# Recurrent state of the small LSTMs: second column block kept in its PSUM half order, with SBUF-to-SBUF DMAs supplying the recurrent matmul operand

A Trainium2 kernel in raw Bass, reviewed for correctness before it was run.

## The reference

~~~python
import numpy as np
import jax
import jax.numpy as jnp
def _softmax(x, axis=-1):
    return jax.nn.softmax(x, axis=axis)
def _gelu(x):
    return jax.nn.gelu(x, approximate=True)
def _silu(x):
    return jax.nn.silu(x)
def _sigmoid(x):
    return jax.nn.sigmoid(x)
def _layernorm(x, axis=-1, eps=1e-05):
    m = jnp.mean(x, axis=axis, keepdims=True)
    v = jnp.var(x, axis=axis, keepdims=True)
    return (x - m) / jnp.sqrt(v + eps)
def _scatter_add(tgt, idx, src, axis=0):
    return tgt.at[idx].add(src)
def _segment_sum(src, seg, n):
    return jax.ops.segment_sum(src, seg, n)
kernel_name = 'mk_rec_standalone_d1_rec_r8_b161b8'
def setup_inputs(seed: int=0):
    np.random.seed(seed)
    _w = jnp.asarray
    def _rec_inputs():
        import jax
        import jax.numpy as jnp
        _rk = jax.random.key(seed)
        r_goby_idx = jax.random.randint(jax.random.fold_in(_rk, 1), (2048,), 0, 100, jnp.int32)
        r_is_indel = jax.random.randint(jax.random.fold_in(_rk, 2), (2048,), 0, 2, jnp.int32)
        r_matches_ref = jax.random.randint(jax.random.fold_in(_rk, 3), (2048,), 0, 2, jnp.int32)
        r_from_seq = jax.random.randint(jax.random.fold_in(_rk, 4), (2048, 64), 0, 85, jnp.int32)
        r_to_seq = jax.random.randint(jax.random.fold_in(_rk, 5), (2048, 64), 0, 85, jnp.int32)
        r_count_fwd = jax.random.randint(jax.random.fold_in(_rk, 6), (2048,), 28, 99994, jnp.int32)
        r_count_rev = jax.random.randint(jax.random.fold_in(_rk, 7), (2048,), 22, 12498, jnp.int32)
        r_nwf_numbers = jax.random.randint(jax.random.fold_in(_rk, 8), (11, 2048, 32), 0, 100, jnp.int32)
        r_nwf_freqs = jax.random.randint(jax.random.fold_in(_rk, 9), (11, 2048, 32), 0, 1000, jnp.int32)
        return (r_goby_idx, r_is_indel, r_matches_ref, r_from_seq, r_to_seq, r_count_fwd, r_count_rev, r_nwf_numbers, r_nwf_freqs)
    r_goby_idx, r_is_indel, r_matches_ref, r_from_seq, r_to_seq, r_count_fwd, r_count_rev, r_nwf_numbers, r_nwf_freqs = _rec_inputs()
    def _L0_rec_setup():
        import jax, jax.numpy as jnp
        import numpy as np
        B = 512
        LS = 64
        LN = 32
        FM = [0, 0, 1, 1, 2, 2, 3, 3, 4, 5, 5]
        def lstm_last(x, Wx, Wh, b):
            Bs, H = (x.shape[0], Wh.shape[0])
            def step(carry, xt):
                h, c = carry
                g = xt @ Wx + h @ Wh + b
                i, f, gg, o = jnp.split(g, 4, axis=-1)
                c = jax.nn.sigmoid(f) * c + jax.nn.sigmoid(i) * jnp.tanh(gg)
                h = jax.nn.sigmoid(o) * jnp.tanh(c)
                return ((h, c), None)
            init = (jnp.zeros((Bs, H), x.dtype), jnp.zeros((Bs, H), x.dtype))
            (h, _), _ = jax.lax.scan(step, init, jnp.swapaxes(x, 0, 1))
            return h
        key = jax.random.key(seed)
        ks = jax.random.split(key, 24)
        s = 0.1
        inp = {}
        inp['goby_idx'] = jax.random.randint(ks[0], (B,), 0, 100)
        inp['is_indel'] = jax.random.randint(ks[1], (B,), 0, 2)
        inp['matches_ref'] = jax.random.randint(ks[2], (B,), 0, 2)
        inp['from_seq'] = jax.random.randint(ks[3], (B, LS), 0, 85)
        inp['to_seq'] = jax.random.randint(ks[4], (B, LS), 0, 85)
        inp['count_fwd'] = jax.random.randint(ks[5], (B,), 0, 12500)
        inp['count_rev'] = jax.random.randint(ks[6], (B,), 0, 12500)
        inp['nwf_numbers'] = jax.random.randint(ks[7], (11, B, LN), 0, 100)
        inp['nwf_freqs'] = jax.random.randint(ks[8], (11, B, LN), 0, 1000)
        inp['goby_emb'] = jax.random.normal(ks[9], (100, 4)) * s
        inp['bool_emb'] = jax.random.normal(ks[10], (2, 2)) * s
        inp['count_emb'] = jax.random.normal(ks[11], (12500, 5)) * s
        inp['base_emb'] = jax.random.normal(ks[12], (85, 6)) * s
        inp['seq_Wx'] = jax.random.normal(ks[13], (6, 256)) * s
        inp['seq_Wh'] = jax.random.normal(ks[14], (64, 256)) * s
        inp['seq_b'] = jnp.zeros((256,))
        inp['nwf_num_emb'] = jax.random.normal(ks[15], (6, 1000, 4)) * s
        inp['nwf_freq_emb'] = jax.random.normal(ks[16], (6, 1000, 4)) * s
        inp['nwf_Wx'] = jax.random.normal(ks[17], (6, 8, 32)) * s
        inp['nwf_Wh'] = jax.random.normal(ks[18], (6, 8, 32)) * s
        inp['nwf_b'] = jnp.zeros((6, 32))
        inp['reduce_W'] = jax.random.normal(ks[19], (234, 64)) * s
        inp['reduce_b'] = jnp.zeros((64,))
        return inp
    _L0_rec_all = _L0_rec_setup()
    _L0_rec_in = {k: v for k, v in _L0_rec_all.items() if k in ('goby_emb', 'bool_emb', 'count_emb', 'base_emb', 'seq_Wx', 'seq_Wh', 'seq_b', 'nwf_num_emb', 'nwf_freq_emb', 'nwf_Wx', 'nwf_Wh', 'nwf_b', 'reduce_W', 'reduce_b')}
    del _L0_rec_all
    return {'r_goby_idx': r_goby_idx, 'r_is_indel': r_is_indel, 'r_matches_ref': r_matches_ref, 'r_from_seq': r_from_seq, 'r_to_seq': r_to_seq, 'r_count_fwd': r_count_fwd, 'r_count_rev': r_count_rev, 'r_nwf_numbers': r_nwf_numbers, 'r_nwf_freqs': r_nwf_freqs, 'L0_rec_goby_emb': _L0_rec_in['goby_emb'], 'L0_rec_bool_emb': _L0_rec_in['bool_emb'], 'L0_rec_count_emb': _L0_rec_in['count_emb'], 'L0_rec_base_emb': _L0_rec_in['base_emb'], 'L0_rec_seq_Wx': _L0_rec_in['seq_Wx'], 'L0_rec_seq_Wh': _L0_rec_in['seq_Wh'], 'L0_rec_seq_b': _L0_rec_in['seq_b'], 'L0_rec_nwf_num_emb': _L0_rec_in['nwf_num_emb'], 'L0_rec_nwf_freq_emb': _L0_rec_in['nwf_freq_emb'], 'L0_rec_nwf_Wx': _L0_rec_in['nwf_Wx'], 'L0_rec_nwf_Wh': _L0_rec_in['nwf_Wh'], 'L0_rec_nwf_b': _L0_rec_in['nwf_b'], 'L0_rec_reduce_W': _L0_rec_in['reduce_W'], 'L0_rec_reduce_b': _L0_rec_in['reduce_b']}
def reference(r_goby_idx, r_is_indel, r_matches_ref, r_from_seq, r_to_seq, r_count_fwd, r_count_rev, r_nwf_numbers, r_nwf_freqs, L0_rec_goby_emb, L0_rec_bool_emb, L0_rec_count_emb, L0_rec_base_emb, L0_rec_seq_Wx, L0_rec_seq_Wh, L0_rec_seq_b, L0_rec_nwf_num_emb, L0_rec_nwf_freq_emb, L0_rec_nwf_Wx, L0_rec_nwf_Wh, L0_rec_nwf_b, L0_rec_reduce_W, L0_rec_reduce_b):
    import jax
    import jax.numpy as jnp
    def _L0_rec_ref(goby_emb, bool_emb, count_emb, base_emb, seq_Wx, seq_Wh, seq_b, nwf_num_emb, nwf_freq_emb, nwf_Wx, nwf_Wh, nwf_b, reduce_W, reduce_b, goby_idx, is_indel, matches_ref, from_seq, to_seq, count_fwd, count_rev, nwf_numbers, nwf_freqs):
        import jax, jax.numpy as jnp
        import numpy as np
        B = 512
        LS = 64
        LN = 32
        FM = [0, 0, 1, 1, 2, 2, 3, 3, 4, 5, 5]
        def lstm_last(x, Wx, Wh, b):
            Bs, H = (x.shape[0], Wh.shape[0])
            def step(carry, xt):
                h, c = carry
                g = xt @ Wx + h @ Wh + b
                i, f, gg, o = jnp.split(g, 4, axis=-1)
                c = jax.nn.sigmoid(f) * c + jax.nn.sigmoid(i) * jnp.tanh(gg)
                h = jax.nn.sigmoid(o) * jnp.tanh(c)
                return ((h, c), None)
            init = (jnp.zeros((Bs, H), x.dtype), jnp.zeros((Bs, H), x.dtype))
            (h, _), _ = jax.lax.scan(step, init, jnp.swapaxes(x, 0, 1))
            return h
        fm = jnp.array(FM)
        m_from = lstm_last(base_emb[from_seq], seq_Wx, seq_Wh, seq_b)
        m_to = lstm_last(base_emb[to_seq], seq_Wx, seq_Wh, seq_b)
        def enc(ne, fe, Wx, Wh, b, nums, fr):
            x = jnp.concatenate([ne[nums], fe[fr]], axis=-1)
            return lstm_last(x, Wx, Wh, b)
        nwf = jax.vmap(enc)(nwf_num_emb[fm], nwf_freq_emb[fm], nwf_Wx[fm], nwf_Wh[fm], nwf_b[fm], nwf_numbers, nwf_freqs)
        nwf = jnp.swapaxes(nwf, 0, 1).reshape(goby_idx.shape[0], 11 * 8)
        feats = jnp.concatenate([goby_emb[goby_idx], bool_emb[is_indel], bool_emb[matches_ref], m_from, m_to, count_emb[count_fwd], count_emb[count_rev], nwf], axis=-1)
        return jax.nn.relu(feats @ reduce_W + reduce_b)
    y = _L0_rec_ref(L0_rec_goby_emb, L0_rec_bool_emb, L0_rec_count_emb, L0_rec_base_emb, L0_rec_seq_Wx, L0_rec_seq_Wh, L0_rec_seq_b, L0_rec_nwf_num_emb, L0_rec_nwf_freq_emb, L0_rec_nwf_Wx, L0_rec_nwf_Wh, L0_rec_nwf_b, L0_rec_reduce_W, L0_rec_reduce_b, r_goby_idx, r_is_indel, r_matches_ref, r_from_seq, r_to_seq, r_count_fwd, r_count_rev, r_nwf_numbers, r_nwf_freqs)
    return y
_drawn_inputs = setup_inputs
def setup_inputs(seed=0):
    import zlib
    import numpy as np
    out = dict(_drawn_inputs(seed))
    spreads = {'L0_rec_seq_b': (0.0, 0.1), 'L0_rec_nwf_b': (0.0, 0.1), 'L0_rec_reduce_b': (0.0, 0.1)}
    factors = {}
    for name, (base, spread) in spreads.items():
        noise = np.random.default_rng([zlib.crc32(name.encode()), seed]).standard_normal(out[name].shape)
        drawn = base * np.exp(spread * noise) if base else spread * noise
        out[name] = jnp.asarray(drawn.astype(out[name].dtype))
    for name, factor in factors.items():
        out[name] = (out[name] * factor).astype(out[name].dtype)
    return out
~~~

## The kernel before

This version passed the check below.

Parts that the change does not touch are left out, as marked.

~~~python
from contextlib import ExitStack
from itertools import zip_longest
import numpy as np
import concourse.bass as bass
from concourse import mybir
F32 = mybir.dt.float32
BF16 = mybir.dt.bfloat16
I32 = mybir.dt.int32
I16 = mybir.dt.int16
U8 = mybir.dt.uint8
ALU = mybir.AluOpType
ACT = mybir.ActivationFunctionType
P = 128
B = 2048
SLOTS = B // P
LANES = P
SEQ_T, NWF_T = 64, 32
TOK_ROWS = 96
SEQ_H, SEQ_E, VOCAB = 64, 6, 85
NWF_H, NWF_E, NWF_ROWS = 8, 8, 1000
FEATURES = 11
COLS = FEATURES * LANES
SETS = [(0, 2), (2, 2), (4, 2), (6, 2), (8, 1), (9, 2)]
NSETS = len(SETS)
OUT = 64
CH = 512
CELLS = []
# ... lines 28 to 33 left out
NCELLS = len(CELLS)
NUMBER = {x: n for n, x in enumerate(CELLS)}
PARTS = [((0, 512, ((0, 0, 256), (1, 256, 256))), (512, 512, ((2, 0, 256), (3, 256, 256)))),
         ((1152, 256, ((5, 0, 256),)), (1024, 128, ((4, 0, 128),)))]
GATES = [(2, ACT.Tanh), (0, ACT.Sigmoid), (1, ACT.Sigmoid), (3, ACT.Sigmoid)]
FORGET = 2
PAIRS = []
# ... lines 41 to 45 left out
NPAIRS = len(PAIRS)
ALL_PAIRS = NPAIRS * NWF_T
SET_LAST = [max(j for j, pair in enumerate(PAIRS) if pair[0][1] == m) for m in range(NSETS)]
STORED = [[0, 1, 2, 3, 5, 4], [4, 0, 1, 2, 3, 5]]
# ... lines 50 to 54 left out
PAIRS_AT = [[] for _ in CELLS]
SETS_AT = [[] for _ in CELLS]
# ... lines 57 to 65 left out
AHEAD, X_RING = 2, 3
LOW_RING, HIGH_RING, HOT_RING, KEPT_RING = 4, 5, 2, 4
# ... lines 68 to 71 left out
LAST = NCELLS - 1
LAST_SEQ = NUMBER["seq", SEQ_T - 1, 1]
USES = [("sx", _s) for _s in range(AHEAD)]
# ... lines 75 to 85 left out
USE = {x: n for n, x in enumerate(USES)}
LOW_BASE, LOW_BITS = 128.0, 0x4300
HIGH_BASE, HIGH_BITS = 128.0, 0x4300
SMALL_DIMS = 19
REST = FEATURES * NWF_H + SMALL_DIMS
X_ROWS = 9 * SEQ_E
C_ID, C_RED, C_DIAG, C_LOW, C_HIGH, C_SEQ, C_XP, C_ALL = 0, 128, 192, 256, 257, 258, 259, 262
# ... lines 93 to 95 left out
def build(nc, goby_idx, is_indel, matches_ref, from_seq, to_seq, count_fwd, count_rev, numbers, freqs,
# ... lines 97 to 99 left out
    with ctx:
        def sb(name, shape, dt, stack=ctx):
            return stack.enter_context(nc.sbuf_tensor(name, shape, dt))
        def sem(name):
            return ctx.enter_context(nc.semaphore(name))
        low_dram = nc.dram_tensor("low_digits", [NWF_T, 2 * FEATURES, 4, CH], BF16, kind="Internal").ap()
        high_dram = nc.dram_tensor("high_digits", [NWF_T, FEATURES, 4, 2, CH], U8, kind="Internal").ap()
        tok_dram = nc.dram_tensor("seq_tokens", [SEQ_T, SLOTS // 2, 2, 2, LANES], BF16, kind="Internal").ap()
        h_dram = nc.dram_tensor("last_h", [SLOTS, NWF_H, COLS], F32, kind="Internal").ap()
# ... lines 109 to 129 left out
        NT = 2 * NSETS + 1
# ... lines 131 to 133 left out
        XB = 4 * SEQ_H
# ... lines 135 to 141 left out
        tp = [prep.enter_context(nc.psum_tensor(f"tp{n}", [P, 4, LANES], BF16)) for n in range(4)]
# ... lines 143 to 158 left out
        PASSES = [(0, "seq"), (1, "seq"), (2, "low"), (2, "high"), (3, "low"), (3, "high")]
        GROUPS = [2] * 2 + [FEATURES] * 4
        STORES = [2] * 2 + [4, 8] * 2
# ... lines 162 to 174 left out
        def store_pass(sp, n):
# ... lines 176 to 182 left out
            else:
                for r in range(4):
                    rows = half[32 * r:32 * r + 32, :]
                    if kind == "low":
                        sp.dma_start(low_dram[:, FEATURES * (k - 2):FEATURES * (k - 1), r, :],
                                     rows.rearrange("p (u c) -> p u c", c=CH)).then_inc(s_stored[n % 2], 16)
                        continue
                    whole, one, pairs = (0, 10, 0) if k == 2 else (1, 0, 6)
# ... lines 191 to 217 left out
        late_dmas.append((seq_out_w[:, :], reduce_W[8:136, :]))
        def gather_small(pool, places):
            for n, s in places:
                table = (goby_emb, bool_emb, bool_emb, count_emb, count_emb)[n]
# ... lines 222 to 225 left out
        SMALL = [(n, s) for n in range(5) for s in range(SLOTS)]
        EARLY = 36
        LATE = 4
        with nc.Block() as block:
            @block.sync
            def _(sp):
                for n, src in enumerate((goby_idx, is_indel, matches_ref, count_fwd, count_rev)):
                    sp.dma_start(few_in[:, n, :], src.rearrange("(b s) -> b s", s=SLOTS)).then_inc(s_few, 16)
                for k, src in enumerate((from_seq, to_seq)):
                    sp.dma_start(seq_in[k][:, :], src.rearrange("(b s) t -> b (s t)", s=SLOTS)).then_inc(s_in[k], 16)
                sp.dma_start(cst[:, :], consts).then_inc(s_cst, 16)
                for k, src in enumerate((numbers, freqs)):
                    sp.dma_start(nwf_in[k][:, :].rearrange("p (j c) -> p j c", j=FEATURES),
                                 src.rearrange("j (b s) t -> b j (s t)", s=SLOTS)).then_inc(s_in[2 + k], 16)
# ... lines 240 to 256 left out
            def _(act):
                for n, (k, kind) in enumerate(PASSES):
                    if n >= 2:
                        act.wait_ge(s_stored[n % 2], 16 * stores_before(n))
                    for grp in range(GROUPS[n]):
                        at = groups_before[n] + grp
                        act.wait_ge(s_turned, at + 1)
                        nc.scalar.copy(turned_at(n, grp), tp[at % 4][:, :, :]).then_inc(s_evicted, 1)
            @block.gpsimd
            def _(pool):
                nc.gpsimd.memset(small_rows[:, :, :], 0.0).then_inc(s_small_set, 1)
                pool.wait_ge(s_small_set, 1)
                nc.gpsimd.memset(small_rows[:, :, 18:19], 1.0).then_inc(s_small_set, 1)
                pool.wait_ge(s_small_set, 2)
                pool.wait_ge(s_few_idx, 1)
                gather_small(pool, SMALL[:EARLY])
            @block.vector
            def _(dve):
# ... lines 275 to 281 left out
                nc.vector.memset(xb_f[:, :], 0.0).then_inc(s_zero, 1)
                def in_range(near, wrap, src, rows):
                    link(nc.vector.tensor_scalar(near, src, float(-rows), float(rows - 1), ALU.max, ALU.min))
                    link(nc.vector.tensor_scalar(wrap, near, 0.0, float(rows), ALU.is_lt, ALU.mult))
                    link(nc.vector.tensor_tensor(near, near, wrap, ALU.add))
                dve.wait_ge(s_few, 16 * 5)
                for n, rows in enumerate((100, 2, 2, 12500, 12500)):
                    in_range(few_f[:, n, :], few_idx[:, n, :], few_in[:, n, :], rows)
                nc.vector.tensor_copy(few_idx[:, :, :], few_f[:, :, :]).then_inc(s_few_idx, 1)
                dve.wait_ge(s_cst, 16)
                link(nc.vector.tensor_copy(ident_bf[:, :], cst[:, C_ID:C_ID + P]))
                for n, (k, kind) in enumerate(PASSES):
                    w = SLOTS * SEQ_T if k < 2 else nidx
                    if kind != "high":
                        dve.wait_ge(s_in[k], 16)
                        in_range(near[:, 0:w], wrap[:, 0:w], seq_in[k][:, :] if k < 2 else nwf_in[k - 2][:, :],
                                 VOCAB if k < 2 else NWF_ROWS)
                    if n >= 2:
                        dve.wait_ge(s_turned, groups_before[n - 1])
                    if kind == "seq":
                        last = nc.vector.tensor_copy(dig[n % 2][:, 0:w], near[:, 0:w])
                    else:
                        if kind == "low":
                            digit = (127, LOW_BITS, ALU.bitwise_and, ALU.bitwise_or)
                        else:
                            digit = (7, HIGH_BITS, ALU.logical_shift_right, ALU.bitwise_or)
                        last = nc.vector.tensor_scalar(dig[n % 2][:, 0:w].bitcast(I16), near[:, 0:w], *digit)
                    last.then_inc(s_digits, 1)
                    dve.wait_ge(s_digits, n + 1)
                def in_parts(parts, left, rest):
# ... lines 312 to 326 left out
                for cols, mask in ((slice(0, XB), C_XP),):
                    link(nc.vector.tensor_scalar(xb_s[:, cols], xb_p[:, 0, cols], cst[:, mask:mask + 1], None, ALU.mult))
                    link(nc.vector.scalar_tensor_tensor(out=xb_t[:, cols], in0=xb_p[:, 1, cols],
                                                        scalar=cst[:, mask + 1:mask + 2], in1=xb_s[:, cols],
                                                        op0=ALU.mult, op1=ALU.add))
                    link(nc.vector.scalar_tensor_tensor(out=xb_s[:, cols], in0=xb_p[:, 2, cols],
                                                        scalar=cst[:, mask + 2:mask + 3], in1=xb_t[:, cols],
                                                        op0=ALU.mult, op1=ALU.add))
                nc.vector.tensor_copy(seq_wx[:, :, :].rearrange("p g u -> p (g u)"), xb_s[:, 0:4 * SEQ_H])
            @block.tensor
            def _(pe):
                for n in range(len(PASSES)):
                    pe.wait_ge(s_digits, n + 1)
                    for grp in range(GROUPS[n]):
                        at = groups_before[n] + grp
                        if at >= 4:
                            pe.wait_ge(s_evicted, at - 3)
                        for q in range(4):
                            block_at = (4 * grp + q) * P
                            last = nc.tensor.transpose(tp[at % 4][:, q, :], dig[n % 2][:, block_at:block_at + P],
                                                       ident_bf[:, :])
                        last.then_inc(s_turned, 1)
        prep.close()
        work = ExitStack()
        seq_h = sb("seq_h", [P, 2, 2, CH], F32, work)
        nwf_h = [sb(f"nwf_h{k}", [P, p[1] + q[1]], F32, work) for k, (p, q) in enumerate(PARTS)]
        seq_c = sb("seq_c", [P, 2, 2 * CH], F32, work)
        nwf_c = [sb(f"nwf_c{k}", [P, p[1] + q[1]], F32, work) for k, (p, q) in enumerate(PARTS)]
        nwf_x = sb("nwf_x", [P, 2, COLS], F32, work)
        seq_x = sb("seq_x", [P, X_RING, 2, CH], BF16, work)
        tok = sb("tok", [TOK_ROWS, 2, 4 * CH], BF16, work)
        seq_hot = sb("seq_hot", [TOK_ROWS, 2, 4 * CH], BF16, work)
        low = sb("low", [P, LOW_RING, 2, 4 * CH], BF16, work)
        high = sb("high", [P, HIGH_RING, 2, CH], U8, work)
        hot = sb("hot", [P, HOT_RING, 2, 4 * CH], BF16, work)
        kept = sb("kept", [P, KEPT_RING, 2, CH], F32, work)
        gates = {g: sb(f"gate{g}", [P, 2, 2 * CH], F32, work) for g in (0, 1, 3)}
        ig = sb("ig", [P, 2, 2 * CH], F32, work)
        tanh_c = sb("tanh_c", [P, 2, 2 * CH], F32, work)
        end = low[:, :, :, :].rearrange("p a b c -> p (a b c)").bitcast(F32)
        y_at, rest_at = 4 * LANES, 4 * LANES + SLOTS * OUT
        small = end[:, 0:y_at]
        y = end[:, y_at:rest_at].rearrange("b (s o) -> b s o", s=SLOTS)
        rest = end[0:REST, rest_at:rest_at + B].rearrange("k (s b) -> k s b", s=SLOTS)
        ab = [work.enter_context(nc.psum_tensor(f"ab{n}", [P, 2, CH], F32)) for n in range(2)]
        f_ps = work.enter_context(nc.psum_tensor("f_ps", [P, 2, CH], F32))
        e_ps = work.enter_context(nc.psum_tensor("e_ps", [P, 2, CH], F32))
        tok_here = [sem(f"tok_here{n}") for n in range(2)]
        seq_hot_ready = sem("seq_hot_ready")
        ab_ready = sem("ab_ready")
        ab_done = sem("ab_done")
        f_ready = sem("f_ready")
        f_done = sem("f_done")
        low_here = [sem(f"low_here{n}") for n in range(LOW_RING)]
        high_here = [sem(f"high_here{n}") for n in range(HIGH_RING)]
        hot_ready = sem("hot_ready")
        looked_up = sem("looked_up")
        kept_ready = sem("kept_ready")
        ig_ready = sem("ig_ready")
        c_scaled = sem("c_scaled")
        c_ready = sem("c_ready")
        tanh_ready = sem("tanh_ready")
        h_ready = sem("h_ready")
        state_set = sem("state_set")
        nwf_w_ready = sem("nwf_w_ready")
        h_in_dram = [sem(f"h_in_dram{c}") for c in range(2)]
        rest_here = sem("rest_here")
        y_summed = sem("y_summed")
        y_ready = sem("y_ready")
        y_stored = sem("y_stored")
        def widths(n):
            kind, _, k = CELLS[n]
            return (CH, CH) if kind == "seq" else (PARTS[k][0][1], PARTS[k][1][1])
        def flat(bank):
            return bank[:, :, :].rearrange("p b c -> p (b c)")
        def in_sbuf(n):
            return slice(0, sum(widths(n)))
        def in_psum(n):
            wp, wq = widths(n)
            return slice(CH - wp, CH + wq)
        def h_of(n):
            kind, _, k = CELLS[n]
            return seq_h[:, k, :, :].rearrange("p b c -> p (b c)") if kind == "seq" else nwf_h[k][:, :]
        def c_of(n):
            kind, _, k = CELLS[n]
            return seq_c[:, k, :] if kind == "seq" else nwf_c[k][:, :]
        def begin_use(pe, what):
            at_least(pe, ab_done, USE[what] - 1)
            return ab[USE[what] % 2]
        def ab_is_done(eng, what):
            at_least(eng, ab_done, USE[what] + 1)
        def load_tokens(sp, s):
            step, k = divmod(s, 2)
            at_least(sp, seq_hot_ready, s - 1)
            sp.dma_start(tok[:, s % 2, :],
                         tok_dram[step:step + 1, 4 * k:4 * k + 4, :, :, :].rearrange("t h z o l -> t (h z o l)")
                         .to_broadcast([TOK_ROWS, 4 * CH])).then_inc(tok_here[s % 2], 16)
        def seq_compare(dve, s):
            at_least(dve, tok_here[s % 2], 16 * (s // 2 + 1))
            if s >= 2:
                at_least(dve, ab_ready, USE["sx", s - 2] + 1)
            nc.vector.tensor_scalar(seq_hot[:, s % 2, :], tok[:, s % 2, :], cst[0:TOK_ROWS, C_SEQ:C_SEQ + 1], None,
                                    ALU.is_equal).then_inc(seq_hot_ready, 1)
        def seq_lookup(pe, s):
            at_least(pe, seq_hot_ready, s + 1)
            to = begin_use(pe, ("sx", s))
            view = seq_hot[:, s % 2, :].rearrange("p (q h z l) -> p q h z l", q=2, h=2, z=2)
            for q in range(2):
                for z in range(2):
                    for c in range(2):
                        last = nc.tensor.matmul(to[64 * z + 32 * c:64 * z + 32 * c + 32, q, :],
                                                seq_tab[0:TOK_ROWS, 32 * c:32 * c + 32], view[:, q, :, z, :],
                                                start=True, stop=True)
            last.then_inc(ab_ready, 1)
        def seq_store_x(act, s):
            act.wait_ge(ab_ready, USE["sx", s] + 1)
            nc.scalar.copy(seq_x[:, s % X_RING, :, :], ab[USE["sx", s] % 2][:, :, :]).then_inc(ab_done, 1)
        def load_pair(sp, p):
            step, j = divmod(p, NPAIRS)
            k = stored_pair(j)
            at_least(sp, hot_ready, p - LOW_RING + 1)
            sp.dma_start(low[:, p % LOW_RING, :, :],
                         low_dram[step:step + 1, 2 * k:2 * k + 2, :, :].rearrange("t u r c -> t u (r c)")
                         .to_broadcast([P, 2, 4 * CH])).then_inc(low_here[p % LOW_RING], 16)
            at_least(sp, kept_ready, p - HIGH_RING + 1)
            for g in range(4):
                sp.dma_start(high[32 * g:32 * g + 32, p % HIGH_RING, :, :].rearrange("p u c -> p (u c)"),
                             high_dram[step, k, g:g + 1, :, :].rearrange("g u c -> g (u c)")
                             .to_broadcast([32, 2 * CH])).then_inc(high_here[p % HIGH_RING], 16)
        def compare_pair(dve, p):
            at_least(dve, low_here[p % LOW_RING], 16 * (p // LOW_RING + 1))
            at_least(dve, looked_up, p - HOT_RING + 1)
            nc.vector.tensor_scalar(hot[:, p % HOT_RING, :, :].rearrange("p u c -> p (u c)"),
                                    low[:, p % LOW_RING, :, :].rearrange("p u c -> p (u c)"),
                                    cst[:, C_LOW:C_LOW + 1], None, ALU.is_equal).then_inc(hot_ready, 1)
        def look_up(pe, p):
            at_least(pe, hot_ready, p + 1)
            at_least(pe, kept_ready, p)
            for i, (ty, m, _) in enumerate(PAIRS[p % NPAIRS]):
                for part in range(3):
                    for g in range(4):
                        last = nc.tensor.matmul(e_ps[32 * g:32 * g + 32, i, :], tab[:, part, 2 * m + ty, :],
                                                hot[:, p % HOT_RING, i, g * CH:(g + 1) * CH],
                                                start=(part == 0), stop=(part == 2))
            last.then_inc(looked_up, 1)
        def keep_wanted(dve, p):
            at_least(dve, high_here[p % HIGH_RING], 4 * 16 * (p // HIGH_RING + 1))
# ... lines 474 to 482 left out
        def set_input(pe, r, m):
            first, last_pair = SET_LAST[m] - (SETS[m][1] == 2), SET_LAST[m]
            at_least(pe, kept_ready, NPAIRS * r + last_pair + 1)
            to = begin_use(pe, ("x", r, m))
            n = SETS[m][1] * LANES
            units = [(ty, k, q, p, i) for p in range(first, last_pair + 1)
                     for i, (ty, _, quads) in enumerate(PAIRS[p]) for k, q in enumerate(quads)]
            for ty, k, q, p, i in units:
                last = nc.tensor.matmul(to[32 * q:32 * q + 32, 0, 0:n], cst[:, C_RED + 32 * ty:C_RED + 32 * ty + 32],
                                        kept[:, (NPAIRS * r + p) % KEPT_RING, i, k * n:(k + 1) * n],
                                        start=(ty == 0), stop=(ty == 1))
            last.then_inc(ab_ready, 1)
        def sum_sets(pe, n):
            for r, m in SETS_AT[n]:
                set_input(pe, r, m)
        def store_x(act, r, m):
            f, count = SETS[m]
            what = ("x", r, m)
            act.wait_ge(ab_ready, USE[what] + 1)
            nc.scalar.copy(nwf_x[:, r % 2, f * LANES:(f + count) * LANES],
                           ab[USE[what] % 2][:, 0, 0:count * LANES]).then_inc(ab_done, 1)
        def store_sets(act, n):
            for r, m in SETS_AT[n]:
                store_x(act, r, m)
        def gate(pe, n, g):
            kind, step, k = CELLS[n]
            place = GATES[g][0]
            h = h_of(n)
            wp = widths(n)[0]
            if g == 0:
                if kind == "seq":
                    ab_is_done(pe, ("sx", 2 * step + k))
                else:
                    ab_is_done(pe, ("x", step, 3 if k == 0 else 5))
                if step:
                    at_least(pe, h_ready, NUMBER[kind, step - 1, k] + 1)
            if g == FORGET:
                at_least(pe, c_ready, n)
                bank = f_ps
            else:
                bank = begin_use(pe, ("gate", n, g))
            def tiles(lhs, rhs, spans, start, stop):
                for block, span in enumerate(spans):
                    if span is None:
                        continue
                    a, b = span
                    for half in range(2):
                        rows = slice(64 * half, 64 * half + 64)
                        to = 64 * (half ^ block)
                        cols = slice(CH - wp + a, CH - wp + b) if block == 0 else slice(CH + a, CH + b)
                        last = nc.tensor.matmul(flat(bank)[to:to + 64, cols], lhs(rows, half, block),
                                                rhs(rows, block, a, b), start=start, stop=stop)
                return last
            def h_rhs(rows, block, a, b):
                return h[rows, wp * block + a:wp * block + b]
            if kind == "seq":
                x = seq_x[:, (2 * step + k) % X_RING, :, :]
                every = ((0, CH), (0, CH))
                tiles(lambda rows, half, block: seq_wx[rows, place, :],
                      lambda rows, block, a, b: x[rows, block, a:b], every, True, False)
                last = tiles(lambda rows, half, block: seq_wh[rows, place, :], h_rhs, every, False, True)
            else:
                x = nwf_x[:, step % 2, :]
                for sets in zip_longest(*(block[2] for block in PARTS[k])):
                    spans = [s and (s[1], s[1] + s[2]) for s in sets]
                    tiles(lambda rows, half, block: nwf_w[rows, 1 - half, sets[block][0], place, :],
                          lambda rows, block, a, b: x[rows, PARTS[k][block][0] + a:PARTS[k][block][0] + b],
                          spans, True, False)
                    last = tiles(lambda rows, half, block: nwf_w[rows, half, sets[block][0], place, :],
                                 h_rhs, spans, False, True)
            last.then_inc(f_ready if g == FORGET else ab_ready, 1)
        def pieces(n, g):
            kind, _, k = CELLS[n]
            wp = widths(n)[0]
            if kind == "seq":
                return [(block, CH * block, CH, None) for block in range(2)]
            return [(block, wp * block + a, c, nwf_bias[:, m, GATES[g][0]:GATES[g][0] + 1])
                    for block in range(2) for m, a, c in PARTS[k][block][2]]
        def at_h(to, of, parts, function):
            for block, a, c, bias in parts:
                for half in range(2):
                    rows = slice(64 * half, 64 * half + 64) if block else slice(0, P)
                    there = slice(64 - 64 * half, 128 - 64 * half) if block else rows
                    if block or not half:
                        last = nc.scalar.activation(to[rows, a:a + c], of[there, a:a + c], function,
                                                    bias=0.0 if bias is None else bias[there, :])
            return last
        def in_place(to, of, n, g):
            if CELLS[n][0] == "seq":
                return nc.scalar.activation(to, of, GATES[g][1])
            for _, a, c, bias in pieces(n, g):
                last = nc.scalar.activation(to[:, a:a + c], of[:, a:a + c], GATES[g][1], bias=bias)
            return last
        def activate(act, n, g):
            what = ("gate", n, g)
            act.wait_ge(ab_ready, USE[what] + 1)
            at_least(act, h_ready if g == 3 else ig_ready, n - 1)
            to, of = gates[g][:, n % 2, in_sbuf(n)], flat(ab[USE[what] % 2])[:, in_psum(n)]
            last = at_h(to, of, pieces(n, g), GATES[g][1]) if g == 3 else in_place(to, of, n, g)
            last.then_inc(ab_done, 1)
        def activate_f(act, n):
            act.wait_ge(f_ready, n + 1)
            f = flat(f_ps)[:, in_psum(n)]
            in_place(f, f, n, FORGET).then_inc(f_done, 1)
        def input_product(pool, n):
            cols = in_sbuf(n)
            ab_is_done(pool, ("gate", n, 1))
            at_least(pool, c_ready, n - 1)
            nc.gpsimd.tensor_tensor(ig[:, n % 2, cols], gates[0][:, n % 2, cols], gates[1][:, n % 2, cols],
                                    ALU.mult).then_inc(ig_ready, 1)
        def scale_c(dve, n):
            if n == 0:
                dve.wait_ge(state_set, 1)
            dve.wait_ge(f_done, n + 1)
            f = flat(f_ps)[:, in_psum(n)]
            nc.vector.tensor_tensor(f, c_of(n), f, ALU.mult).then_inc(c_scaled, 1)
        def add_c(dve, n):
            dve.wait_ge(c_scaled, n + 1)
            dve.wait_ge(ig_ready, n + 1)
            nc.vector.tensor_tensor(c_of(n), ig[:, n % 2, in_sbuf(n)], flat(f_ps)[:, in_psum(n)],
                                    ALU.add).then_inc(c_ready, 1)
        def tanh_of(act, n):
            wp, wq = widths(n)
            at_least(act, c_ready, n + 1)
            at_least(act, h_ready, n - 1)
            at_h(tanh_c[:, n % 2, in_sbuf(n)], c_of(n), [(0, 0, wp, None), (1, wp, wq, None)],
                 ACT.Tanh).then_inc(tanh_ready, 1)
        def new_h(pool, n):
            cols = in_sbuf(n)
            at_least(pool, tanh_ready, n + 1)
            ab_is_done(pool, ("gate", n, 3))
            nc.gpsimd.tensor_tensor(h_of(n), gates[3][:, n % 2, cols], tanh_c[:, n % 2, cols],
                                    ALU.mult).then_inc(h_ready, 1)
        def place_nwf_w(dve, z, part):
            src = slice(64 * part, 64 * part + 64)
            row = 64 * (part ^ z)
            nc.vector.tensor_tensor(
                nwf_w[row:row + 64, z, :, :, :].rearrange("p m g (s u) -> p (m g) s u", u=8),
                nwf_rows[src, :, None, :].to_broadcast([64, NSETS * 4, 8, 8]),
                cst[src, None, C_DIAG:C_DIAG + 64].rearrange("p o (s u) -> p o s u", u=8)
                .to_broadcast([64, NSETS * 4, 8, 8]), ALU.mult).then_inc(nwf_w_ready, 1)
        def load_later(sp, p):
            if p < ALL_PAIRS:
                load_pair(sp, p)
        def regroup_h(queue, part):
            kind, step, k = "nwf", NWF_T - 1, part
            queue.wait_ge(h_ready, NUMBER[kind, step, k] + 1)
            (pat, wp, _), (qat, wq, _) = PARTS[k]
            for at, w, a in ((pat, wp, 0), (qat, wq, wp)):
                queue.dma_start(h_dram[:, :, at:at + w].rearrange("s u c -> (s u) c"),
                                nwf_h[k][:, a:a + w]).then_inc(h_in_dram[k], 16)
            queue.wait_ge(h_in_dram[k], 32)
            for j in range(min(pat, qat) // LANES, (min(pat, qat) + wp + wq) // LANES):
                queue.dma_start(rest[NWF_H * j:NWF_H * j + NWF_H, :, :],
                                h_dram[:, :, j * LANES:(j + 1) * LANES].rearrange("s u b -> u s b")
                                ).then_inc(rest_here, 16)
        with nc.Block() as block:
            @block.sync
            def _(sp):
                for s in range(2):
                    load_tokens(sp, s)
                for p in range(LOW_RING):
                    load_pair(sp, p)
                for dst, src in late_dmas:
                    sp.dma_start(dst, src).then_inc(s_late, 16)
                for s in range(2, 2 + AHEAD):
                    load_tokens(sp, s)
                for n in range(NCELLS):
                    for p in PAIRS_AT[n]:
                        load_later(sp, p + LOW_RING)
                    s = later_seq(n)
                    if s is not None and s + 2 < 2 * SEQ_T:
                        load_tokens(sp, s + 2)
                ab_is_done(sp, ("small",))
                for s in range(4):
                    sp.dma_start(rest[FEATURES * NWF_H:REST, s::4, :],
                                 small[32 * s:32 * s + SMALL_DIMS, :].rearrange("d (q b) -> d q b", q=4)
                                 ).then_inc(rest_here, 16)
                for part in range(2):
                    regroup_h(sp, part)
                for z in range(2):
                    sp.wait_ge(y_ready, z + 1)
                    sp.dma_start(out.rearrange("(b s) o -> b s o", s=SLOTS)[:, 8 * z:8 * z + 8, :],
                                 y[:, 8 * z:8 * z + 8, :]).then_inc(y_stored, 16)
                sp.wait_ge(y_stored, 32)
            @block.vector
            def _(dve):
                for s in range(AHEAD):
                    seq_compare(dve, s)
                for p in range(HOT_RING):
                    compare_pair(dve, p)
                for n in range(NCELLS):
                    if n < 4:
                        place_nwf_w(dve, *divmod(n, 2))
                    if n:
# ... lines 678 to 680 left out
                    for p in pairs[:1]:
                        keep_wanted(dve, p)
                    if later_seq(n) is not None:
                        seq_compare(dve, later_seq(n))
                    for p in compared[:2]:
# ... lines 686 to 692 left out
                for z in range(2):
                    dve.wait_ge(y_summed, z + 1)
                    nc.vector.tensor_scalar(y[:, 8 * z:8 * z + 8, :].rearrange("b s o -> b (s o)"), e_ps[:, z, :],
                                            0.0, None, ALU.max).then_inc(y_ready, 1)
            @block.gpsimd
            def _(pool):
                nc.gpsimd.memset(seq_h[:, :, :, :], 0.0)
                nc.gpsimd.memset(seq_c[:, :, :], 0.0)
                for k in range(2):
                    nc.gpsimd.memset(nwf_h[k][:, :], 0.0)
                    last = nc.gpsimd.memset(nwf_c[k][:, :], 0.0)
                last.then_inc(state_set, 1)
                for n in range(NCELLS):
                    if later_seq(n) is not None:
                        pool.wait_ge(seq_hot_ready, later_seq(n) + 1)
                    for p in PAIRS_AT[n][:2][-1:]:
                        pool.wait_ge(hot_ready, min(p + HOT_RING + 1, ALL_PAIRS))
                    input_product(pool, n)
                    if n:
                        new_h(pool, n - 1)
                    gather_small(pool, SMALL[EARLY + LATE * n:EARLY + LATE * (n + 1)])
                new_h(pool, LAST)
            @block.scalar
            def _(act):
                for s in range(AHEAD):
                    seq_store_x(act, s)
                for n in range(NCELLS):
                    is_seq = CELLS[n][0] == "seq"
                    if not is_seq:
                        store_sets(act, n)
# ... lines 723 to 728 left out
                    if not is_seq:
                        tanh_of(act, n - 1)
                    if later_seq(n) is not None:
                        seq_store_x(act, later_seq(n))
                    activate_f(act, n)
# ... lines 734 to 740 left out
            def _(pe):
# ... lines 742 to 744 left out
                for n in range(NCELLS):
                    if n == NUMBER["nwf", 0, 0]:
                        pe.wait_ge(nwf_w_ready, 4)
                    pairs = PAIRS_AT[n]
                    if CELLS[n][0] == "seq":
                        gate(pe, n, 0)
                        for p in pairs[:1]:
                            look_up(pe, p)
                        sum_sets(pe, n)
                    else:
                        sum_sets(pe, n)
                        for p in pairs[:1]:
# ... lines 757 to 759 left out
                    for p in pairs[1:]:
                        look_up(pe, p)
                    if later_seq(n) is not None:
                        seq_lookup(pe, later_seq(n))
                    gate(pe, n, FORGET)
                    gate(pe, n, 3)
                    if n == LAST_SEQ + 1:
                        pe.wait_ge(s_gather, 16 * len(SMALL))
                        to = begin_use(pe, ("small",))
                        rows = small_rows[:, :, :].rearrange("b s d -> b (s d)")
                        for q in range(4):
                            last = nc.tensor.transpose(to[:, 0, q * LANES:(q + 1) * LANES], rows[:, q * P:(q + 1) * P],
                                                       cst[:, C_ID:C_ID + P])
                        last.then_inc(ab_ready, 1)
                y_ps = [e_ps[:, z, :].rearrange("b (s o) -> b s o", s=8) for z in range(2)]
                pe.wait_ge(s_late, 16 * len(late_dmas))
                pe.wait_ge(h_ready, LAST_SEQ + 1)
                for s in range(SLOTS):
                    k, block, at = s // 8, s % 8 // 4, s % 4 * LANES
# ... lines 779 to 781 left out
                for s in range(SLOTS):
                    last = nc.tensor.matmul(y_ps[s // 8][:, s % 8, :], rest[:, s, :], rest_w[:, :],
                                            start=False, stop=(s % 8 == 7), skip_group_check=True)
                    if s % 8 == 7:
                        last.then_inc(y_summed, 1)
        work.close()
def constants():
# ... lines 789 to 802 left out
_INS = ["r_goby_idx", "r_is_indel", "r_matches_ref", "r_from_seq", "r_to_seq", "r_count_fwd", "r_count_rev",
# ... lines 804 to 807 left out
def kernel(**inputs):
# ... lines 809 to 812 left out
    for name in _INS:
        a = np.ascontiguousarray(inputs[name])
        arrays[f"in_{name}"] = a
        args.append(nc.dram_tensor(f"in_{name}", a.shape, mybir.dt.from_np(a.dtype), kind="ExternalInput").ap())
    c = constants()
    arrays["in_consts"] = c
    args.append(nc.dram_tensor("in_consts", c.shape, F32, kind="ExternalInput").ap())
    args.append(nc.dram_tensor("out_y", (B, OUT), F32, kind="ExternalOutput").ap())
# ... lines 821 to 824 left out
~~~

## The change

In the `nwf` cells the second column block leaves the PE with its 64-partition halves exchanged, and ScalarE used to undo this with split activations in the output gate and in tanh(c). The change keeps that block exchanged through the output gate, tanh and `nwf_h`, so ScalarE issues fewer instructions over full partitions. Two DMAs per cell (`move_q`) copy the block into a new buffer `nwf_hq` with the halves put right. The recurrent matmuls of the next step read that buffer, and the final regrouping through DRAM undoes the exchange for the last step.

~~~diff
--- before.py
+++ after.py
@@ -349,8 +349,9 @@
         prep.close()
         work = ExitStack()
         seq_h = sb("seq_h", [P, 2, 2, CH], F32, work)
         nwf_h = [sb(f"nwf_h{k}", [P, p[1] + q[1]], F32, work) for k, (p, q) in enumerate(PARTS)]
+        nwf_hq = [sb(f"nwf_hq{k}", [P, q[1]], F32, work) for k, (p, q) in enumerate(PARTS)]
         seq_c = sb("seq_c", [P, 2, 2 * CH], F32, work)
         nwf_c = [sb(f"nwf_c{k}", [P, p[1] + q[1]], F32, work) for k, (p, q) in enumerate(PARTS)]
         nwf_x = sb("nwf_x", [P, 2, COLS], F32, work)
         seq_x = sb("seq_x", [P, X_RING, 2, CH], BF16, work)
@@ -386,8 +387,9 @@
         c_scaled = sem("c_scaled")
         c_ready = sem("c_ready")
         tanh_ready = sem("tanh_ready")
         h_ready = sem("h_ready")
+        q_moved = [sem(f"q_moved{k}") for k in range(2)]
         state_set = sem("state_set")
         nwf_w_ready = sem("nwf_w_ready")
         h_in_dram = [sem(f"h_in_dram{c}") for c in range(2)]
         rest_here = sem("rest_here")
@@ -515,8 +517,10 @@
                 else:
                     ab_is_done(pe, ("x", step, 3 if k == 0 else 5))
                 if step:
                     at_least(pe, h_ready, NUMBER[kind, step - 1, k] + 1)
+                    if kind == "nwf":
+                        pe.wait_ge(q_moved[k], 32 * step)
             if g == FORGET:
                 at_least(pe, c_ready, n)
                 bank = f_ps
             else:
@@ -533,8 +537,10 @@
                         last = nc.tensor.matmul(flat(bank)[to:to + 64, cols], lhs(rows, half, block),
                                                 rhs(rows, block, a, b), start=start, stop=stop)
                 return last
             def h_rhs(rows, block, a, b):
+                if kind == "nwf" and block:
+                    return nwf_hq[k][rows, a:b]
                 return h[rows, wp * block + a:wp * block + b]
             if kind == "seq":
                 x = seq_x[:, (2 * step + k) % X_RING, :, :]
                 every = ((0, CH), (0, CH))
@@ -577,9 +583,12 @@
             what = ("gate", n, g)
             act.wait_ge(ab_ready, USE[what] + 1)
             at_least(act, h_ready if g == 3 else ig_ready, n - 1)
             to, of = gates[g][:, n % 2, in_sbuf(n)], flat(ab[USE[what] % 2])[:, in_psum(n)]
-            last = at_h(to, of, pieces(n, g), GATES[g][1]) if g == 3 else in_place(to, of, n, g)
+            if g == 3 and CELLS[n][0] == "seq":
+                last = at_h(to, of, pieces(n, g), GATES[g][1])
+            else:
+                last = in_place(to, of, n, g)
             last.then_inc(ab_done, 1)
         def activate_f(act, n):
             act.wait_ge(f_ready, n + 1)
             f = flat(f_ps)[:, in_psum(n)]
@@ -604,14 +613,20 @@
         def tanh_of(act, n):
             wp, wq = widths(n)
             at_least(act, c_ready, n + 1)
             at_least(act, h_ready, n - 1)
-            at_h(tanh_c[:, n % 2, in_sbuf(n)], c_of(n), [(0, 0, wp, None), (1, wp, wq, None)],
-                 ACT.Tanh).then_inc(tanh_ready, 1)
+            if CELLS[n][0] == "seq":
+                last = at_h(tanh_c[:, n % 2, in_sbuf(n)], c_of(n), [(0, 0, wp, None), (1, wp, wq, None)], ACT.Tanh)
+            else:
+                last = nc.scalar.activation(tanh_c[:, n % 2, in_sbuf(n)], c_of(n), ACT.Tanh)
+            last.then_inc(tanh_ready, 1)
         def new_h(pool, n):
             cols = in_sbuf(n)
             at_least(pool, tanh_ready, n + 1)
             ab_is_done(pool, ("gate", n, 3))
+            kind, step, k = CELLS[n]
+            if kind == "nwf" and step:
+                pool.wait_ge(q_moved[k], 32 * step)
             nc.gpsimd.tensor_tensor(h_of(n), gates[3][:, n % 2, cols], tanh_c[:, n % 2, cols],
                                     ALU.mult).then_inc(h_ready, 1)
         def place_nwf_w(dve, z, part):
             src = slice(64 * part, 64 * part + 64)
@@ -620,19 +635,28 @@
                 nwf_w[row:row + 64, z, :, :, :].rearrange("p m g (s u) -> p (m g) s u", u=8),
                 nwf_rows[src, :, None, :].to_broadcast([64, NSETS * 4, 8, 8]),
                 cst[src, None, C_DIAG:C_DIAG + 64].rearrange("p o (s u) -> p o s u", u=8)
                 .to_broadcast([64, NSETS * 4, 8, 8]), ALU.mult).then_inc(nwf_w_ready, 1)
+        def move_q(sp, n):
+            _, step, k = CELLS[n]
+            wp, wq = widths(n)
+            sp.wait_ge(h_ready, n + 1)
+            for half in range(2):
+                sp.dma_start(nwf_hq[k][64 * half:64 * half + 64, :], nwf_h[k][64 - 64 * half:128 - 64 * half, wp:wp + wq]
+                             ).then_inc(q_moved[k], 16)
         def load_later(sp, p):
             if p < ALL_PAIRS:
                 load_pair(sp, p)
         def regroup_h(queue, part):
             kind, step, k = "nwf", NWF_T - 1, part
             queue.wait_ge(h_ready, NUMBER[kind, step, k] + 1)
             (pat, wp, _), (qat, wq, _) = PARTS[k]
-            for at, w, a in ((pat, wp, 0), (qat, wq, wp)):
-                queue.dma_start(h_dram[:, :, at:at + w].rearrange("s u c -> (s u) c"),
-                                nwf_h[k][:, a:a + w]).then_inc(h_in_dram[k], 16)
-            queue.wait_ge(h_in_dram[k], 32)
+            queue.dma_start(h_dram[:, :, pat:pat + wp].rearrange("s u c -> (s u) c"), nwf_h[k][:, 0:wp]
+                            ).then_inc(h_in_dram[k], 16)
+            for half in range(2):
+                queue.dma_start(h_dram[8 * half:8 * half + 8, :, qat:qat + wq].rearrange("s u c -> (s u) c"),
+                                nwf_h[k][64 - 64 * half:128 - 64 * half, wp:wp + wq]).then_inc(h_in_dram[k], 16)
+            queue.wait_ge(h_in_dram[k], 48)
             for j in range(min(pat, qat) // LANES, (min(pat, qat) + wp + wq) // LANES):
                 queue.dma_start(rest[NWF_H * j:NWF_H * j + NWF_H, :, :],
                                 h_dram[:, :, j * LANES:(j + 1) * LANES].rearrange("s u b -> u s b")
                                 ).then_inc(rest_here, 16)
@@ -652,8 +676,10 @@
                         load_later(sp, p + LOW_RING)
                     s = later_seq(n)
                     if s is not None and s + 2 < 2 * SEQ_T:
                         load_tokens(sp, s + 2)
+                    if n >= 2 and CELLS[n - 2][0] == "nwf" and CELLS[n - 2][1] + 1 < NWF_T:
+                        move_q(sp, n - 2)
                 ab_is_done(sp, ("small",))
                 for s in range(4):
                     sp.dma_start(rest[FEATURES * NWF_H:REST, s::4, :],
                                  small[32 * s:32 * s + SMALL_DIMS, :].rearrange("d (q b) -> d q b", q=4)
~~~

## The check

The check is the build for the chip, then a run in the instruction-level simulator with its race detector on. The run must end, and the outputs must be finite and agree with the reference within bounds. The ways it can end:

A. it passes
B. a data race: two accesses to the same memory (SBUF, PSUM or DRAM) that nothing orders, a PSUM bank conflict among them
C. a semaphore race: a wait that different increments can meet, or an increment or clear that is not ordered with a wait and can change what the wait sees
D. deadlock or hang: instructions wait on each other for ever, whether the build finds the cycle, the simulator stops, or the run times out
E. NaN or inf turns up in an output or on the way
F. wrong values: finite, but they differ from the reference by more than the check allows
G. a read of memory that was never written or still holds another tile's data, or an access out of bounds
H. the build refuses the kernel: no space, an operand or instruction that the hardware rules do not allow, or a check of the builder such as low-precision accumulation
I. the chip stops the program with an error

## The review, before the run

**Layout.** For block 1 the PE writes `to = 64 * (half ^ block)`, so gates, c and now h hold slot half `half` at row 64-64*half. `move_q` copies `nwf_h[k][64 - 64 * half:128 - 64 * half, wp:wp + wq]` to rows 64*half of `nwf_hq`. `h_rhs` then pairs rows `half` with `nwf_w[rows, half, ...]`, as before. `in_place` uses an unswapped bias, which is safe if the bias depends only on the unit and repeats over slots; the unchanged gates 0, 1 and 2 already rely on that. `new_h` multiplies operands with equal partitions.

**Final regroup.** It now issues three DMAs and waits for 48. The q block is written to slots `8 * half` from the exchanged rows. The `rest_here` count is unchanged. Safe.

**`q_moved[k]`.** Each moved step adds 2 × 16. PE and Pool both wait for `32 * step`, which is every move of steps 0 to step-1. Step 31 is not moved, and nobody waits for 1024. The next increments need `h_ready` of the current cell, which comes after both waits, so no wait is ambiguous.

**Reuse of `nwf_h`.** Pool waits on `q_moved` before overwriting columns that the DMA reads. Safe.

**Reuse of `nwf_hq`.** The chain is gate 3 matmul, `ab_ready`, ScalarE, `ab_done`, Pool, `h_ready`, then `sp.wait_ge(h_ready, n + 1)`. PE completes in order, so all four gates have read the buffer before it is rewritten. Safe.

**Deadlock.** SP issues `move_q(n - 2)` after the loads of iteration n. Those loads wait for compares and kept pairs of about the same cell. Cells of one part lie about six apart. `new_h(n - 2)` needs only loads issued in earlier iterations. Step 30 of either part has at least two cells after it if the parts alternate. No cycle found.

**Space.** The two new tensors take 2048 + 512 bytes per partition. The visible work tensors then total 175,616 bytes. With roughly 22 KB estimated for the persistent ones, this stays under the approximately 208 KiB usable that the Trainium skill gives in "SBUF — State Buffer".

**First use of `nwf_hq`: the place to trust least.** At step 0, `if step:` skips the waits but not the matmul. The recurrent call `last = tiles(lambda rows, half, block: nwf_w[rows, half, sets[block][0], place, :], h_rhs, spans, False, True)` runs for every step.

For block 1, `h_rhs` now returns `nwf_hq[k][rows, a:b]`. The only writer of that tensor is `move_q`. Its first run for part k waits for the `h_ready` of that same step-0 cell, so it comes after the read.

The old code was covered by `nc.gpsimd.memset(nwf_h[k][:, :], 0.0)`. The Pool prologue clears `seq_h`, `seq_c`, `nwf_h` and `nwf_c`, and the change adds nothing for `nwf_hq`. So gate 0 of cell `("nwf", 0, 0)` reads 512 columns on all 128 partitions that this tensor never received. Part 1 does the same with 128 columns.

**What the bytes hold.** `nwf_hq` starts about 13.5 KiB into the region freed by `prep.close()`, so the bytes are probably leftovers of a preparation tensor. A simulator that refuses such a read stops there. If the bytes were never written they are NaN, which would persist through c.

If finite leftovers were let through, values might even agree. The initial c is zero, so step 0 gives a bounded c, and with forget gates near one half the error would largely fade over 31 steps. That makes a value mismatch unlikely and leaves a small chance of passing. The fix is a memset of both `nwf_hq` tensors before `state_set` is incremented.

Chances: A 0.10, B 0.03, C 0.01, D 0.02, E 0.11, F 0.04, G 0.66, H 0.02, I 0.01.

Forecast: G

## The result

The version read memory that it had not written, or went out of bounds.

~~~text
RuntimeError: Attempt to read data for sbuf tensor nwf_hq0 (id: 42) accessed memory that's potentially conflicting with
  - nwf_in0 (line 102, 
~~~

## The repair

A later version passed the same check. Against the failing version:

~~~diff
--- before.py
+++ after.py
@@ -720,18 +720,19 @@
                     dve.wait_ge(y_summed, z + 1)
                     nc.vector.tensor_scalar(y[:, 8 * z:8 * z + 8, :].rearrange("b s o -> b (s o)"), e_ps[:, z, :],
                                             0.0, None, ALU.max).then_inc(y_ready, 1)
             @block.gpsimd
             def _(pool):
                 nc.gpsimd.memset(seq_h[:, :, :, :], 0.0)
                 nc.gpsimd.memset(seq_c[:, :, :], 0.0)
                 for k in range(2):
                     nc.gpsimd.memset(nwf_h[k][:, :], 0.0)
+                    nc.gpsimd.memset(nwf_hq[k][:, :], 0.0)
                     last = nc.gpsimd.memset(nwf_c[k][:, :], 0.0)
                 last.then_inc(state_set, 1)
                 for n in range(NCELLS):
                     if later_seq(n) is not None:
                         pool.wait_ge(seq_hot_ready, later_seq(n) + 1)
                     for p in PAIRS_AT[n][:2][-1:]:
                         pool.wait_ge(hot_ready, min(p + HOT_RING + 1, ALL_PAIRS))
                     input_product(pool, n)
                     if n:
~~~

## Why

The fault is a buffer that became a matmul operand without taking over the initialisation of the buffer it replaced.

Before the change, the recurrent operand of both column blocks came from `nwf_h[k]`. The Pool prologue cleared it with `nc.gpsimd.memset(nwf_h[k][:, :], 0.0)`. That is the reference's initial state, `jnp.zeros((Bs, H), x.dtype)`. The change makes `h_rhs` return `nwf_hq[k][rows, a:b]` for block 1 of the `nwf` cells and adds no memset for the new tensors.

The order of events for part 0 is as follows.

1. `prep.close()` releases the preparation tensors, and the `work` tensors are then allocated. By the visible shapes `seq_h` takes 8192 bytes per partition, `nwf_h0` 4096 and `nwf_h1` 1536. `nwf_hq0` therefore starts 13824 bytes into that region and is 2048 bytes long. The message names `nwf_in0` as potentially conflicting with these bytes.
2. PE reaches cell `("nwf", 0, 0)`. Its `if step:` is false, so neither the `h_ready` wait nor the `q_moved` wait applies.
3. The call `last = tiles(lambda rows, half, block: nwf_w[rows, half, sets[block][0], place, :],` is not under that `if`. It runs at step 0 as well. For block 1 of part 0 its spans are columns 0 to 256 and 256 to 512 of `nwf_hq[0]`.
4. The only writer of `nwf_hq` is `move_q`. For step 0 it waits with `sp.wait_ge(h_ready, n + 1)` for the h of the same cell, and that h depends on the matmuls of item 3. The first write must come after the first read.

The simulator therefore finds a read of `nwf_hq0` in bytes that may still belong to `nwf_in0` and refuses it. The message, as far as it is printed, names no instruction or cell. From step 1 on, the wait for `32 * step` guarantees that both halves, 128 partitions by all `wq` columns, have been written. `h_rhs` is the only visible reader. Step 0 is what remains.

The repair is one line, `nc.gpsimd.memset(nwf_hq[k][:, :], 0.0)`, inside the loop over both parts. It is a cure and not only a way to quiet the checker. Zero is the value that the recurrence needs at step 0, and the x contribution is already in PSUM when the recurrent product is added.

The new memset stands before the `nwf_c` memset, so `last` is still the final one and `last.then_inc(state_set, 1)` still comes after all of them. It also stands beside the `nwf_h` memset, whose step-0 read by PE needed the same ordering. The repaired version passed the check with its race detector on. The repair contains nothing unrelated.

`nwf_hq1` had the same gap for its 128 columns. The run stopped at `nwf_hq0`, so that failure was not observed by itself. The message is cut off after `nwf_in0`, so it is not settled whether other tensors overlapped too. What the output would have been with the old bytes is also not settled.

## On a chip

By the code, yes: the step-0 matmuls would take whatever earlier bytes lay in SBUF instead of zeros, and nothing in the kernel would stop them. The size of the harm is open. If the bytes were still the int32 inputs of 0 to 99 from `nwf_in0`, they would be tiny subnormals as fp32 and might change almost nothing, but correctness would then hang on leftovers; no chip run is shown.

## The review in hindsight

The review chose the right letter and the right lines. The deciding step was to ask what happens at step 0, where `if step:` skips the waits but the call with `h_rhs` still runs. It then listed the writers of `nwf_hq` and found only `move_q`, whose first run waits for the `h_ready` of the cell that does the reading. Comparing this with the Pool prologue, which clears `nwf_h` but not the new tensor, closed the case.

It also worked out that `nwf_hq` lies in the region freed by `prep.close()` and so chose stale bytes over NaN. The message confirmed this by naming `nwf_in0`. The fix it proposed, a memset of both tensors before `state_set` is incremented, is the repair.

One point stayed looser than it needed to be. The remark that values "might even agree" rested on the error fading over 31 steps. It did not consider what the old bytes could hold, such as small integers read as fp32. That did not affect the forecast.

## What to carry to other kernels

When a change redirects an operand to a new buffer, list everything that gave the old buffer its first contents, memsets in a prologue included, and look for the same on the new one. In a recurrence, trace the first trip separately: a guard such as `if step:` may skip the wait while the read still runs. If the only writer waits for a result of the first reader, the first read can never be covered, and memory reused from a closed stack may then supply another tensor's bytes.
